# A change to a kernel

A Trainium2 kernel in Tile. Each change is traced through the code before it is run; then its result is given, and at the end why.

## The inputs

From the reference program:

~~~python
kernel_name = 'mk_decoder_postln_d4_seqx_r8_a9c818'
~~~

The reference program's inputs, by name, type and shape:

~~~text
x: float32 [16, 64, 128]
ctx_1024: float32 [16, 64, 128]
mask_BxSx1_ff1: float32 [16, 64, 1]
mask_BxS2_bk0: bool [16, 64]
mask_SxS2_bk1: bool [64, 64]
mask_Bx1xSxS2_ik1: int32 [16, 1, 64, 64]
L0_attn_Wq_w: float32 [128, 128]
L0_attn_Wq_b: float32 [128]
L0_attn_Wk_w: float32 [128, 128]
L0_attn_Wk_b: float32 [128]
L0_attn_Wv_w: float32 [128, 128]
L0_attn_Wv_b: float32 [128]
L0_attn_Wo_w: float32 [128, 128]
L0_attn_Wo_b: float32 [128]
L0_attn_Ww_w: float32 [16, 128]
L0_attn_Ww_b: float32 [16]
L0_attn_Wr_w: float32 [16, 128]
L0_attn_Wr_b: float32 [16]
L0_xattn_WQ: float32 [128, 128]
L0_xattn_bQ: float32 [128]
L0_xattn_WK: float32 [128, 128]
L0_xattn_bK: float32 [128]
L0_xattn_WV: float32 [128, 128]
L0_xattn_bV: float32 [128]
L0_xattn_WO: float32 [128, 128]
L0_xattn_bO: float32 [128]
L0_ffn_wqkv: float32 [2, 128, 1536]
L0_ffn_q_scale: float32 [2, 64]
L0_ffn_k_scale: float32 [2, 64]
L0_ffn_wo: float32 [2, 512, 128]
L0_ffn_ln_g: float32 [2, 128]
L0_ffn_ln_b: float32 [2, 128]
L0_ffn_w1: float32 [2, 128, 682]
L0_ffn_b1: float32 [2, 682]
L0_ffn_w2: float32 [2, 341, 128]
L0_ffn_b2: float32 [2, 128]
L1_attn_W_qkv: float32 [384, 128]
L1_xattn_Wq: float32 [128, 128]
L1_xattn_bq: float32 [128]
L1_xattn_Wk: float32 [128, 128]
L1_xattn_bk: float32 [128]
L1_xattn_Wv: float32 [128, 128]
L1_xattn_bv: float32 [128]
L1_xattn_Wo: float32 [128, 128]
L1_xattn_bo: float32 [128]
L1_ffn_scores: float32 [512, 8]
L1_ffn_expert_weights: float32 [512, 2]
L1_ffn_top_experts: int32 [512, 2]
L1_ffn_w1: float32 [128, 1024]
L1_ffn_w2: float32 [1024, 128]
L2_attn_W_in: float32 [128, 128]
L2_attn_b_in: float32 [128]
L2_attn_W_out: float32 [128, 128]
L2_attn_b_out: float32 [128]
L2_attn_decay: float32 []
L2_attn_mix: float32 []
L2_xattn_Wqkv: float32 [128, 384]
L2_xattn_bqkv: float32 [384]
L2_xattn_Wo: float32 [128, 128]
L2_xattn_bo: float32 [128]
L2_ffn_w_router: float32 [16, 128]
L2_ffn_gate_up_proj: float32 [16, 128, 512]
L2_ffn_down_proj: float32 [16, 256, 128]
L2_ffn_w_gate: float32 [256, 128]
L2_ffn_w_up: float32 [256, 128]
L2_ffn_w_down: float32 [128, 256]
L3_attn_W_q: float32 [128, 128]
L3_attn_W_k: float32 [128, 128]
L3_attn_W_v: float32 [128, 128]
L3_attn_W_o: float32 [128, 128]
L3_attn_b_o: float32 [128]
L3_attn_rel_emb: float32 [511, 8]
L3_xattn_Wq: float32 [128, 128]
L3_xattn_Wk: float32 [128, 128]
L3_xattn_Wv: float32 [128, 128]
L3_xattn_Wo: float32 [128, 128]
L3_ffn_Wg: float32 [8, 128]
L3_ffn_W1: float32 [8, 128, 512]
L3_ffn_b1: float32 [8, 512]
L3_ffn_W2: float32 [8, 512, 128]
L3_ffn_b2: float32 [8, 128]
~~~

## The kernel

This version passes the check below. Parts that the changes do not touch are left out, as marked.

~~~python
from contextlib import ExitStack
import numpy as np
import concourse.bacc as bacc
import concourse.bass as bass
import concourse.tile as tile
from concourse import mybir
from concourse._compat import with_exitstack
from concourse.bass_utils import run_bass_kernel_spmd
F32 = mybir.dt.float32
BF16 = mybir.dt.bfloat16
I32 = mybir.dt.int32
U8 = mybir.dt.uint8
AF = mybir.ActivationFunctionType
ALU = mybir.AluOpType
AX = mybir.AxisListType
PSUM = bass.MemoryType.PSUM
DRAM = bass.MemoryType.DRAM
P = 128
B, S, D = 16, 64, 128
N = B * S
HALF = 512
# ... lines 22 to 28 left out
        self.pool, self.shape, self.dtype, self.named = pool, shape, dtype, named
        self.name, self.real = named["name"], None
    def get(self):
        if self.real is None:
            self.real = self.pool.real().tile(self.shape, self.dtype, **self.named)
        return self.real
# ... lines 35 to 39 left out
    def __init__(self, room, at=None, ops=()):
# ... lines 41 to 43 left out
        self.at = at
# ... lines 45 to 57 left out
    def rearrange(self, pattern, **sizes):
        if self.done():
            return self.get().rearrange(pattern, **sizes)
        left, right = [
            [g.split() for g in side.replace("(", "|").replace(")", "|").split("|")]
            for side in pattern.split("->")
        ]
        groups = []
        for k, names in enumerate(left):
            groups += [names] if k % 2 else [[n] for n in names]
        dims = {}
        for names, size in zip(groups, self.at.shape):
            known = int(np.prod([sizes[n] for n in names if n in sizes]))
            free = [n for n in names if n not in sizes]
            for n in names:
                dims[n] = sizes.get(n)
            if free:
                dims[free[0]] = size // known
        flat = [n for names in groups for n in names]
        a = self.at.reshape([dims[n] for n in flat])
        out, order = [], []
        for k, names in enumerate(right):
            for g in [names] if k % 2 else [[n] for n in names]:
                out.append(int(np.prod([dims[n] for n in g])))
                order += g
        a = a.transpose([flat.index(n) for n in order]).reshape(out)
        return View(self.room, a, self.ops + (("rearrange", (pattern,), sizes),))
    def unsqueeze(self, axis):
        if self.done():
            return self.get().unsqueeze(axis)
        return View(self.room, np.expand_dims(self.at, axis), self.ops + (("unsqueeze", (axis,), {}),))
    def to_broadcast(self, shape):
        if self.done():
            return self.get().to_broadcast(shape)
        return View(
            self.room, np.broadcast_to(self.at, shape), self.ops + (("to_broadcast", (shape,), {}),)
        )
    def get(self):
        t = self.room.get()
        for name, args, named in self.ops:
            t = getattr(t, name)(*args, **named)
        return t
    def box(self):
        cols = int(np.prod(self.room.shape[1:]))
        low, high = int(self.at.flat[0]), int(self.at[tuple(n - 1 for n in self.at.shape)])
        last = self.at[(0,) + tuple(n - 1 for n in self.at.shape[1:])]
        return self.room.name, (low // cols, high // cols + 1, low % cols, int(last) % cols + 1)
class Pool:
    def __init__(self, script, name, bufs, open_now=None):
        self.script, self.name, self.bufs, self.now = script, name, bufs, open_now
    def real(self):
        return self.now
    def tile(self, shape, dtype, **named):
        kind = ((self.name, named.get("tag") or named["name"]), named.get("bufs") or self.bufs)
        if self.script.on:
            self.script.rooms[named["name"]] = kind
            return View(Room(self, shape, dtype, named))
        t = self.now.tile(shape, dtype, **named)
        self.script.rooms[t.tensor.name] = kind
        return t
# ... lines 118 to 124 left out
    return bass.IndirectOffsetOnAxis(ap=ap, axis=0)
# ... lines 126 to 142 left out
def _box(a):
# ... lines 144 to 148 left out
    if t is None:
        return None
    if not hasattr(a, "ap"):
        a = a[:]
    ap = [tuple(x) for x in a.ap]
    shape = [n for _, n in ap]
    if isinstance(t, bass.DRamTensorHandle):
        return None if t.name.startswith("in_") else (t.name, (0, 1, 0, 1), shape, a.dtype)
    row = ap[0][0] or 1
# ... lines 158 to 164 stand in the diff
        self.outs, self.ins = [], []
        self.then = named.pop("then", None)
        for k, a in enumerate(args):
# ... lines 168 to 170 left out
    def note(self, a, out):
        if isinstance(a, Late):
            self.note(a.view, out)
            if a.choice is not None:
# ... lines 175 to 191 left out
    def cost(self):
# ... lines 193 to 195 left out
        if self.engine == "tensor":
# ... lines 197 to 199 left out
            rows, width = still[2][0], int(np.prod(self.outs[0][2][1:]))
            cols = self.outs[0][2][0]
# ... lines 202 to 214 left out
        if ALU.pow in self.args or ALU.pow in self.named.values():
            return 0.4 + 0.155 * n
        if self.method == "tensor_scalar":
            return 0.25 + 0.9e-3 * n
        return 0.06 + (2.4e-3 if ALU.add in self.args else 2.05e-3) * n
class Watched:
    def __init__(self, engine, name, script):
        self._engine, self._name, self._script = engine, name, script
    def __getattr__(self, method):
        def call(*args, **named):
            if self._script.on:
# ... lines 226 to 231 stand in the diff
        return call
class Machine:
    def __init__(self, nc, script):
        self._nc = nc
        for e in ("tensor", "vector", "scalar", "gpsimd", "sync"):
            setattr(self, e, Watched(getattr(nc, e), e, script))
    def __getattr__(self, name):
        return getattr(self._nc, name)
class Node:
    def __init__(self, engine, first):
        self.engine, self.first, self.items = engine, first, []
        self.before, self.after, self.tiles = {}, [], {}
        self.cost, self.level, self.table, self.lead = 0.0, 0.0, None, 0.0
class Script:
    def __init__(self, tc):
# ... lines 247 to 252 stand in the diff
    def mark(self):
        self.marks.add(len(self.ops))
    def step(self, call, after, before, passed=()):
        self.steps.append((len(self.ops), call, set(after), set(before), passed))
    def in_bank(self, name):
        return name in self.rooms and self.rooms[name][0][0] == "pp"
    def pool_of(self, name):
        return self.rooms[name][0][0] if name in self.rooms else None
    def nodes(self):
        nodes, last, steps = [], {}, list(self.steps)
        walls = []
        for at, op in enumerate(self.ops):
            while steps and steps[0][0] <= at:
                _, call, ends, begins, passed = steps.pop(0)
# ... lines 267 to 292 left out
            for write, (name, box, *_) in sides:
                bank = self.in_bank(name)
# ... lines 295 to 318 left out
    def hold_rooms(self, nodes):
# ... lines 320 to 327 left out
        for tag, tiles in by_tag.items():
# ... lines 329 to 331 left out
            for old, new in zip(tiles, tiles[bufs:]):
                for u in users[new]:
                    if any(x in users[new] for x in u.before):
                        continue
                    for x in users[old]:
                        if x is not u:
                            u.before[x] = max(u.before.get(x, 0.0), 0.1 if x.engine != u.engine else 0.0)
        return {t: u for t, u in users.items() if self.in_bank(t)}
    def order(self, nodes):
        users = self.hold_rooms(nodes)
        for n in nodes:
            for b in n.before:
                b.after.append(n)
        for n in reversed(nodes):
            n.level = n.cost + max([a.level + a.before[n] for a in n.after] or [0.0])
# ... lines 347 to 353 stand in the diff
            opens.setdefault(u[0], []).append(t)
            waits.setdefault(u[0], set()).update(
                b for c in u for b in c.before if b.first < u[0].first
# ... lines 357 to 362 left out
        for n in nodes:
            free.setdefault(n.engine, 0.0)
            waiting.setdefault(n.engine, [])
            if not left[n]:
                waiting[n.engine].append(n)
# ... lines 368 to 381 left out
        while len(order) < len(nodes):
# ... lines 383 to 417 left out
            for a in n.after:
                left[a] -= 1
                ready[a] = max(ready[a], n.end + a.before[n])
                if not left[a]:
                    waiting[a.engine].append(a)
        return order
    def play(self):
        nodes = self.nodes()
        order = self.order(nodes)
        self.on = False
# ... lines 428 to 442 left out
class Kernel:
    def __init__(self, ctx, tc, dram, where):
        self.ctx, self.tc, self.dram, self.where = ctx, tc, dram, where
        self.script = Script(tc)
        self.nc = Machine(tc.nc, self.script)
        nc = self.nc
        self.keep = ctx.enter_context(tc.tile_pool(name="keep", bufs=1))
        self.xp = Pool(self.script, "xp", 2, ctx.enter_context(tc.tile_pool(name="xp", bufs=2)))
        self.lnp = Pool(self.script, "lnp", 2, ctx.enter_context(tc.tile_pool(name="lnp", bufs=2)))
        self.scratch = ctx.enter_context(tc.tile_pool(name="scratch", bufs=1, space=DRAM))
        self.tiles = {}
        self.local = ExitStack()
        self.lbp = Pool(
            self.script, "lbp", 2,
            self.local.enter_context(tc.tile_pool(name="lbp", bufs=2, side="right")),
        )
# ... lines 459 to 477 stand in the diff
                out=xt,
                in_=dram["x"][h * HALF : (h + 1) * HALF, :].rearrange("(a p) d -> p a d", p=P),
            )
            self.xt.append(xt)
        wide = dram["wide"]
        self.wide = self.keep.tile([P, wide.shape[1]], F32, tag="wide", name="wide")
        nc.sync.dma_start(
# ... lines 485 to 491 stand in the diff
        nc.gpsimd.memset(self.minus, -0.5)
        self.rows_in, self.rows_out = {}, {}
        for tag in ("sw", "tt"):
# ... lines 495 to 500 left out
        self.before = self.keep.tile([P, P], BF16, tag="before", name="before")
# ... lines 502 to 504 left out
    def load_small(self):
        nc, dram, keep = self.nc, self.dram, self.keep
        src = dram["mask_f"]
# ... lines 508 to 513 left out
        kp, am = dram["mask_kp"], dram["mask_am"]
        words = S // 4
        self.kp = self.lap.tile([P, 8, words], I32, tag="kp", name="kp")
        self.am = self.lap.tile([P, 2 * words], I32, tag="am", name="am")
        self.kt = self.lap.tile([P, 2], I32, tag="kt", name="kt")
        nc.sync.dma_start(out=self.kt, in_=dram["mask_kt"])
        for j in range(2):
            rows = slice(64 * j, 64 * j + 64)
# ... lines 522 to 527 left out
        for i, name in enumerate(("decay", "mix")):
            src = dram[name]
# ... lines 530 to 533 left out
    def load(self, *packs):
        for pack in packs:
            src = self.dram[pack]
            if pack in ("w0", "early", "w1", "w2", "local"):
                t = (self.lap if pack in ("w0", "early") else self.lbp).tile([P, src.shape[1]], F32, tag=pack, name=pack, bufs=1)
            else:
                pool = self.keep
                if pack in ("w9", "w10", "wt"):
                    pool = self.late
                elif pack in ("w5", "w7"):
                    pool = self.moe["sw"]
                t = pool.tile(
                    [P, src.shape[1]], F32, tag=pack, name=pack
                )
            self.nc.sync.dma_start(out=t, in_=src)
            self.tiles[pack] = t
    def g(self, name):
        pack, at, width = self.where[name]
        return self.tiles[pack][:, at : at + width]
# ... lines 553 to 727 stand in the diff
        nc.sync.dma_start(out=rest, in_=src.rearrange("a b -> (a b)").rearrange("(p n) -> p n", n=n))
        part = self.keep.tile([P, 3, n], BF16, tag=f"{tag}_part", name=f"{tag}_part")
        for i in range(3):
            nc.vector.tensor_copy(part[:, i, :], rest)
            if i < 2:
                nc.vector.tensor_tensor(rest, rest, part[:, i, :], ALU.subtract)
        mem = self.scratch.tile([3, width], BF16, tag=f"{tag}_mem", name=f"{tag}_mem")
        nc.sync.dma_start(out=mem.rearrange("c (p n) -> p c n", n=n), in_=part)
        return mem
    def pick(self, hot, left, falling, mx, cut, E, tag):
# ... lines 738 to 742 left out
        first = cut(4)
        nc.vector.tensor_reduce(first, eq, AX.X, ALU.max)
        nc.vector.tensor_tensor(hot, eq, first.unsqueeze(2).to_broadcast([P, 4, E]), ALU.is_equal)
    def route(self, h, tag, E, top, wr):
        nc, wp = self.nc, self.wp
        nm, K = f"{tag}{h}", 4 * top
        x, xt = self.x[h], self.xt[h]
        room = wp.tile([P, 1024], F32, tag=f"q4{h}", name=f"{nm}_small", bufs=1)
        at = [0]
# ... lines 752 to 756 left out
        ps = self.bank([P, 4, E], f"{nm}_pl")
# ... lines 758 to 777 left out
        pp = self.bank([P, 5, E], f"{nm}_pp")
        nc.tensor.matmul(pp, self.before, every, start=True, stop=False)
# ... lines 780 to 808 left out
        nc.vector.tensor_tensor_scan(end, self.g("one")[:, 0:E], nt, 0.0, ALU.mult, ALU.add)
# ... lines 810 to 854 left out
        nc.vector.tensor_scalar(values[:, 0, :, :], mine, self.g("row"), None, ALU.mult)
# ... lines 856 to 861 left out
        T = 7 if fixed else 15
# ... lines 863 to 895 left out
        nc, wp, nm = self.nc, self.wp, f"{tag}{h}"
        u0, k = units[0], len(units)
        rows = wp.tile([P, 2, D], F32, tag=f"ao{h}", name=f"{nm}_rows{u0}")
# ... lines 899 to 907 left out
            nc.tensor.transpose(pr[:, a, 0:n], rows[0:n, a, :], self.g("ident")[0:n, 0:n])
# ... lines 909 to 912 left out
        group, tc = f"{tag}{h}_back", self.tc
# ... lines 914 to 933 left out
        nc, wp, tag, E = self.nc, self.wp, "sw", 16
        nm, x, xt = f"sw{h}", self.x[h], self.xt[h]
        owner, index, _, _ = yield from self.route(h, tag, E, 1, "sw_wr")
# ... lines 937 to 949 left out
        ps = self.bank([P, 4, D], f"{nm}_ps")
        for i in range(4):
            self.group(ps[:, i, :], [(hid[:, f, bass.ts(i, P)], dn[:, f, :]) for f in range(2)])
        base = self.lnp.tile([P, 4, D], F32, tag=f"base{h}", name=f"base_{nm}", bufs=1)
# ... lines 954 to 957 left out
        ident = self.g("ident")
# ... lines 959 to 1026 left out
        stats = self.stats_of(h, nm)
# ... lines 1028 to 1033 left out
        nc, wp, tag, E = self.nc, self.wp, "tt", 8
# ... lines 1035 to 1042 left out
        w1, w2 = self.tt_w1, self.tt_w2.rearrange("p e c m -> p (e c m)")
# ... lines 1044 to 1074 left out
        stats = self.stats_of(h, nm)
# ... lines 1076 to 1092 left out
        nc, dram = self.nc, self.dram
# ... lines 1094 to 1105 left out
        nc, dram = self.nc, self.dram
        self.tt_w1 = self.moe["tt"].tile([P, 8 * HALF], F32, tag="w1", name="tt_w1")
        self.tt_w2 = self.moe["tt"].tile([P, 8, 4, D], F32, tag="w2", name="tt_w2")
# ... lines 1109 to 1117 left out
        self.tt_b1s = self.moe["tt"].tile([3, 8 * HALF], BF16, tag="b1", name="tt_b1s")
        self.tt_b2s = self.moe["tt"].tile([3, 8 * D], BF16, tag="b2", name="tt_b2s")
        nc.sync.dma_start(out=self.tt_b1s, in_=self.tt_b1)
        nc.sync.dma_start(out=self.tt_b2s, in_=self.tt_b2)
    def open_work(self):
        tc = self.tc
        self.stage = ExitStack()
        enter = self.stage.enter_context
        self.wp = Pool(self.script, "wp", 2, enter(tc.tile_pool(name="wp", bufs=2)))
        self.pp = Pool(self.script, "pp", 1, enter(tc.tile_pool(name="pp", bufs=1, space=PSUM)))
# ... lines 1128 to 1130 left out
            self.tc.tile_pool(name=f"moe_{name}", bufs=1, side="right")
# ... lines 1132 to 1134 left out
    def bank(self, shape, name, tag="t", bufs=2):
        return self.pp.tile(shape, F32, tag=tag, name=name, bufs=bufs)
    def two(self, name):
        return self.pp.tile([P, 2, HALF], F32, tag="s", name=name, bufs=3)
# ... lines 1139 to 1149 left out
        self.script.lead = 0.0
# ... lines 1151 to 1163 left out
        hs = self.wp.tile([P, 8, S], F32, tag=f"hs{h}", name=name, bufs=1)
# ... lines 1165 to 1170 left out
        ps = self.bank([P, HALF], name)
        for i in range(4):
            self.nc.tensor.transpose(ps[:, bass.ts(i, P)], src[:, i, :], self.g("ident"))
        return ps
    def norm(self, h, y, stats, tag):
        nc = self.nc
        st, mv, rstd = stats
# ... lines 1178 to 1180 left out
        xt = self.xp.tile([P, 4, D], F32, tag=f"xt{h}", name=f"xt_{tag}{h}")
# ... lines 1182 to 1185 left out
        self.xt[h] = xt
    def end(self, h, y, stats, tag, to="x"):
# ... lines 1188 to 1190 left out
        ps = self.turn(self.xt[h], f"px_{tag}{h}")
# ... lines 1192 to 1197 left out
    def whole(self, h, ps, base, tag, to="x"):
        nc = self.nc
        y = self.new_y(tag, h)
        stats = self.stats_of(h, tag)
        nc.vector.tensor_tensor(y, ps, base, ALU.add)
        for i in range(4):
            nc.vector.bn_stats(stats[0][:, i, 0, :], y[:, i, :])
        self.end(h, y, stats, tag, to)
    def add_bias(self, h, name, tag):
        t = self.lnp.tile([P, 4, D], F32, tag=f"base{h}", name=f"base_{tag}{h}", bufs=1)
        self.nc.gpsimd.tensor_tensor(
            t, self.xt[h], self.outs[name].unsqueeze(1).to_broadcast([P, 4, D]), ALU.add
        )
        return t
    def out_bias(self, tag, has_v):
# ... lines 1213 to 1219 left out
        ps = self.bank([P, D], f"{tag}_bvo")
# ... lines 1221 to 1223 left out
                start=par == 0, stop=par == 1,
            )
        nc.vector.tensor_tensor(out, ps, bo, ALU.add)
# ... lines 1227 to 1239 stand in the diff
        nc.vector.tensor_copy(am, self.am.bitcast(U8))
        nc.vector.tensor_copy(kt, self.kt.bitcast(U8))
        mp = keep.tile([P, 8, S], BF16, tag="mp", name="mp")
# ... lines 1243 to 1249 stand in the diff
            am[:, 1, :].unsqueeze(1).to_broadcast([P, 8, S]),
            ALU.max,
        )
# ... lines 1253 to 1259 stand in the diff
            mz.append(t)
        ca = []
        for i, name in enumerate(("causal", "causalT")):
            t = keep.tile([P, 1, S], BF16, tag=name, name=f"{name}_b")
            nc.vector.tensor_copy(t[:, 0, :], self.g(name))
            ca.append(t)
        self.mask_of = {"xa0": (mo, mo), "xa2": (mp, mpT), "xa3": tuple(mz), "lb": tuple(ca)}
    def small(self):
        nc, keep = self.nc, self.keep
        for name, width in (("ident", P), ("sel32", 2 * S), ("sel64", 2 * S), ("delta", 4)):
            t = keep.tile([P, width], BF16, tag=f"{name}_b", name=f"{name}_b")
            nc.vector.tensor_copy(t, self.g(name))
            setattr(self, f"{name}_b", t)
        self.causal_b = keep.tile([P, S], BF16, tag="causal_b", name="causal_b")
        nc.vector.tensor_copy(self.causal_b, self.g("causal"))
        self.neg = [[], []]
        for h in range(2):
            for n in range(3):
                t = keep.tile([P, P], BF16, tag=f"neg{h}{n}", name=f"neg{h}{n}")
                nc.gpsimd.memset(t, 0.0)
                self.neg[h].append(t)
        self.neg_at = [0, 0]
    def turned_max(self, h, mx, groups, name):
# ... lines 1283 to 1285 left out
        cols = neg.rearrange("p (g r) -> p g r", g=groups)
        nc.vector.tensor_copy(cols[:, :, 0:8], mx)
        nc.vector.tensor_tensor(cols[:, :, 8:16], mx, cols[:, :, 0:8], ALU.subtract)
        ps = self.bank([P, P], f"{name}_pm")
        nc.tensor.matmul(ps, neg, self.ident_b, start=True, stop=True)
# ... lines 1291 to 1300 left out
    def attention(self, h, tag, hd, scale, kv=None, bias=False, mask=None, by_token=False, to="x"):
        nc = self.nc
        heads, per, wide = D // hd, 32 // hd, hd + 1
        pairs = 8 // per
        units = 4 // pairs
        width = per * S
        T = pairs * P
        wp = self.wp
        kv = self.x[h] if kv is None else kv
        qk = []
        for n, src in (("k", kv), ("q", self.x[h])):
# ... lines 1312 to 1325 left out
        ps = self.bank([P, 4, D], f"{tag}_pv{h}")
# ... lines 1327 to 1341 left out
        stats = self.stats_of(h, tag)
# ... lines 1343 to 1441 left out
                nc.tensor.transpose(ps[:, pr, :], ao[:, pr, :], self.g("ident"))
# ... lines 1443 to 1477 left out
        for _ in range(3):
# ... lines 1479 to 1492 left out
        nc, wp = self.nc, self.wp
        tag, hd, heads, per, wide, pairs = "at3", 8, 16, 4, 9, 2
        width = per * S
        row = 16 * S
        T = pairs * P
# ... lines 1498 to 1560 left out
        base = self.add_bias(h, tag, tag)
        y = self.new_y(tag, h)
        stats = self.stats_of(h, tag)
# ... lines 1564 to 1663 left out
                nc.tensor.transpose(ps[:, pr, :], ao[:, pr, :], self.g("ident"))
# ... lines 1665 to 1689 left out
        wp, lw = self.wp, self.lbw
        def room(pool, tag, shape, name, bufs=1):
# ... lines 1692 to 1694 left out
        flat = [P, 8 * 2 * 65]
        own = [
            {"t1": e[0], "t2": e[2], "rq": room(wp, f"q4{h}", [P, 4, 2 * P], "rq0"),
             "rk": room(wp, f"k4{h}", [P, 4, 2 * P], "rk0"), "vv": room(wp, f"v{h}", flat, "vv0")},
            {"t1": e[1], "t2": room(lw, f"t2{h}", big, "t2"), "rq": room(lw, f"rq{h}", [P, 4, 2 * P], "rq1"),
             "rk": room(lw, f"rk{h}", [P, 4, 2 * P], "rk1"), "vv": room(lw, f"vv{h}", flat, "vv1")},
        ]
# ... lines 1702 to 1742 left out
    def local_layer(self, h, u, l, own, hs, xtok, last=None):
# ... lines 1744 to 1941 left out
        W = 2 * P
# ... lines 1943 to 1977 left out
    def sorted_ffn(self, h):
# ... lines 1979 to 2007 left out
        stats = self.stats_of(h, "sf")
# ... lines 2009 to 2015 left out
    def recurrence(self, h):
# ... lines 2017 to 2028 left out
        base = self.add_bias(h, "rc", "rc")
        yield
        st = wp.tile([P, HALF], F32, tag=f"hs{h}", name=f"rc_st{h}", bufs=1)
# ... lines 2032 to 2034 left out
        po = self.bank([P, 4, D], f"rc_po{h}")
        for i in range(4):
            self.group(po[:, i, :], [(st[:, bass.ts(i, P)], self.g("rc_wout"))])
        self.whole(h, po, base, "rc")
# ... lines 2039 to 2045 stand in the diff
        self.outs["at3"] = self.spread("at3_bo")
        sc = self.scalars
# ... lines 2048 to 2050 left out
        nc.sync.dma_start(out=ew, in_=self.dram["ew"].rearrange("(a p) k -> p a k", p=P))
# ... lines 2052 to 2068 left out
    def first(self, h):
# ... lines 2070 to 2082 left out
        yield from self.attention(h, "xa2", 4, 0.5, c, True, m["xa2"])
        yield from self.switch_ffn(h)
    def third(self, h, out):
# ... lines 2086 to 2091 stand in the diff
            self.tc.tile_pool(name="late", bufs=1, side="right")
        )
        self.open_moe("sw")
    def next_experts(self):
# ... lines 2096 to 2114 stand in the diff
        self.load_switch()
        self.prepare_late()
        self.drive(self.second(0), self.second(1))
        self.drive(self.relative_attention(0), self.relative_attention(1))
        self.script.step(self.next_experts, ("moe_sw",), ("moe_tt",), ("at3_mem",))
        self.load_top2()
        self.drive(self.third(0, out), self.third(1, out))
        self.script.play()
        self.close_work()
        self.moe_stack.close()
@with_exitstack
def decoder(ctx: ExitStack, tc: tile.TileContext, dram, where, out):
    Kernel(ctx, tc, dram, where).run(out)
def _constants():
    f = np.float32
    p = np.arange(P)
    c = {"ident": np.eye(P, dtype=f), "one": np.ones((P, P), f)}
# ... lines 2132 to 2138 stand in the diff
        rows = (p % n < 16)[:, None] & ((p % 8 // 4)[:, None] == np.arange(2)[None, :])
        c[f"sel{n}"] = np.repeat(rows, S, axis=1).astype(f)
    c["delta"] = ((p % 4)[:, None] == np.arange(4)[None, :]).astype(f)
    c["later"] = ((p[:, None] == p[None, :] - 1) & (p % S != 0)[None, :]).astype(f)
    c["upper"] = (p[:, None] < p[None, :]).astype(f)
    c["falling"] = np.tile(np.arange(16, 0, -1, dtype=f), (P, 1))
    for tag, edges, starts, steps in (
        ("sw", [128 * u for u in range(8)] + [1024 + 64 * u for u in range(8)], 64 * np.arange(7), 64 * np.arange(1, 8)),
        ("tt", [128 * u for u in range(16)], 128 * np.arange(15), 128 * np.arange(4)),
    ):
        edges = np.array(edges, dtype=f)
        widths = np.concatenate([edges[:1], edges[1:] - edges[:-1]])
        for name, v in (("edges", edges), ("widths", widths), ("starts", starts), ("steps", steps)):
            c[f"{tag}_{name}"] = np.tile(v.astype(f), (P, 1))
# ... lines 2153 to 2160 left out
    half = np.arange(0, d, 2, dtype=f)
    freqs = t[:, None] * (f(1.0) / f(10000.0) ** (half / f(d)))[None, :]
    freqs = np.concatenate([freqs, freqs], -1)
    base = (half + f(0.4 * d)) / f(1.4 * d)
    scale = base[None, :] ** ((t - S // 2) / f(32))[:, None]
    scale = np.concatenate([scale, scale], -1)
# ... lines 2167 to 2172 left out
def _layout(a):
    packs, where = {}, {}
# ... lines 2175 to 2186 left out
    def col(v):
        return rows_of(v.reshape(-1, 1))
    def by_parity(w, hd):
        m = w.shape[1]
        out = np.zeros((D // hd // 2, 2, hd, 2, 2, m), w.dtype)
        for par in range(2):
            for j in range(2):
                out[:, j, :, par, j, :] = w.reshape(-1, 2, hd, m)[:, par]
        return out.reshape(P, 4 * m)
    def bias_by_parity(v, hd):
# ... lines 2197 to 2208 stand in the diff
        "L0a_br": col(np.repeat(a["L0_attn_Wr_b"], 8)),
        "mask_q": a["mask_BxSx1_ff1"].reshape(8, P).T,
    }
    spreads = {"L0a_bo": a["L0_attn_Wo_b"].reshape(1, -1)}
    rows = {
        "L0a_bkvw": np.concatenate(
            [a["L0_attn_Wk_b"], a["L0_attn_Wv_b"], a["L0_attn_Ww_b"]]
        ).reshape(1, -1)
# ... lines 2217 to 2317 left out
~~~

## The check

Each version is built for the chip and then run in the instruction-level simulator with its race detector on. The run must end, and the outputs must be finite and agree with the reference within bounds. A version can fail by a data race, a semaphore race, a deadlock, NaN or inf, wrong values, a read of memory that it has not written, or a refusal by the build. The simulator fills memory that was never written with NaN and refuses most reads of bytes that still belong to an earlier tile. Tile gives a tile its slot at its first write; tiles of one tag take their slots in the order in which the code first writes them, while other ready work may be reordered; a deadlock over slots is found when the kernel is built.

## Change 1, to the kernel above

~~~diff
--- before.py
+++ after.py
@@ -158,7 +158,7 @@
     part, col = divmod(a.offset, row) if row > 1 else (0, a.offset)
     high = col + sum(s * (n - 1) for s, n in ap[1:]) + 1
     return t.name, (part, part + ap[0][1], col, high), shape, a.dtype
-TABLES = {AF.Exp: 1, AF.Gelu: 2, AF.Gelu_apprx_tanh: 2, AF.Tanh: 1}
+TABLES = {AF.Sqrt: 3, AF.Exp: 1, AF.Gelu: 2, AF.Gelu_apprx_tanh: 2, AF.Tanh: 1}
 class Op:
     def __init__(self, engine, method, args, named):
         self.engine, self.method, self.args, self.named = engine, method, args, named
@@ -226,6 +226,8 @@
                 self._script.ops.append(Op(self._name, method, args, named))
                 self._script.ops[-1].lead = self._script.lead
                 return None
+            if method == "dma_start":
+                self._script.loaded(named["out"])
             return getattr(self._engine, method)(
                 *map(real, args), **{k: real(a) for k, a in named.items()}
             )
@@ -247,6 +249,13 @@
         self.tc, self.nc, self.on = tc, tc.nc, False
         self.ops, self.rooms, self.marks, self.steps = [], {}, set(), []
         self.lead = 0.0
+        self.arrive, self.issued, self.moved = {}, 0.7, 2.0
+    def loaded(self, out):
+        self.issued += 0.5
+        size = 4.0 * float(np.prod([n for _, n in out.ap] if hasattr(out, "ap") else out.shape))
+        self.moved = max(self.moved, self.issued + 1.0) + size / 330e3
+        t = out.tensor.name
+        self.arrive[t] = max(self.arrive.get(t, 0.0), self.moved + 2.0)
     def start(self):
         self.on = True
         self.ops, self.marks, self.steps = [], set(), []
@@ -347,7 +356,7 @@
         for n in nodes:
             n.level += n.lead
         left = {n: len(n.before) for n in nodes}
-        ready = {n: 0.0 for n in nodes}
+        ready = {n: max([self.arrive.get(t, 0.0) for t in n.tiles] or [0.0]) for n in nodes}
         todo = {t: len(u) for t, u in users.items()}
         opens, waits = {}, {}
         for t, u in users.items():
@@ -459,19 +468,23 @@
         self.late = Pool(self.script, "late", 1)
         self.moe = {n: Pool(self.script, f"moe_{n}", 1) for n in ("sw", "tt")}
         self.early = ExitStack()
-        self.lap = self.early.enter_context(tc.tile_pool(name="lap", bufs=1, side="right"))
-        self.x, self.xt = [], []
-        for h in range(2):
-            x = self.xp.tile([P, HALF], F32, tag=f"x{h}", name=f"x_in{h}", bufs=1)
-            nc.sync.dma_start(out=x, in_=dram["xT"][:, bass.ts(h, HALF)])
-            self.x.append(x)
-        self.load("cols", "w0")
-        self.load("const", "early")
+        self.lap = Pool(
+            self.script, "lap", 1,
+            self.early.enter_context(tc.tile_pool(name="lap", bufs=1, side="right")),
+        )
+        self.x, self.xt = [None, None], []
+        self.xb = self.lap.tile([P, N], F32, tag="xb", name="x_in")
+        nc.sync.dma_start(out=self.xb, in_=dram["xT"])
+        self.load("w0", "cols")
         rows = dram["rows"]
-        self.rows = self.lap.tile([1, rows.shape[1]], F32, tag="rows", name="rows")
-        nc.sync.dma_start(out=self.rows, in_=rows)
+        self.kvw_bias = self.lap.tile([P, rows.shape[1]], F32, tag="rows", name="rows")
+        nc.sync.dma_start(
+            out=self.kvw_bias, in_=bass.AP(rows.tensor, rows.offset, [[0, P], [1, rows.shape[1]]])
+        )
+        self.load("early", "const")
         self.ctxT = self.keep.tile([P, N], F32, tag="ctxT", name="ctxT")
         nc.sync.dma_start(out=self.ctxT, in_=dram["ctxT"])
+        self.load("w1")
         for h in range(2):
             xt = self.xp.tile([P, 4, D], F32, tag=f"xt{h}", name=f"xt_in{h}")
             nc.sync.dma_start(
@@ -485,7 +498,7 @@
             out=self.wide, in_=bass.AP(wide.tensor, wide.offset, [[0, P], [1, wide.shape[1]]])
         )
         self.load_small()
-        self.load("w1", "local", "w2", "w3", "w4", "w6")
+        self.load("local", "w2", "w3", "w4", "w6")
         self.eps = self.keep.tile([P, 1], F32, tag="eps", name="eps")
         nc.gpsimd.memset(self.eps, EPS)
         self.minus = self.keep.tile([P, 1], F32, tag="minus", name="minus")
@@ -553,175 +566,117 @@
     def spread(self, name):
         _, at, width = self.where[name]
         return self.wide[:, at : at + width]
-    def xcat(self, t):
-        return self.x[t // 8][:, (t % 8) * S : (t % 8) * S + S]
-    def row(self, name):
-        _, at, width = self.where[name]
-        return self.rows[:, at : at + width]
-    def psum(self, pool, name, tag="t"):
-        return pool.tile([P, HALF], F32, tag=tag, name=name)
     def group(self, out, pairs):
         for n, (lhsT, rhs) in enumerate(pairs):
             self.nc.tensor.matmul(out, lhsT, rhs, start=n == 0, stop=n == len(pairs) - 1)
-    def bias_rows(self, out, name):
-        ones = self.g("one")[0:1, : out.shape[0]]
-        self.nc.tensor.matmul(out, ones, self.row(name), start=False, stop=True)
-    def base(self, bias, tag):
-        if bias is None:
-            return self.xt
-        out = []
-        for h in range(2):
-            t = self.lnp.tile([P, 4, D], F32, tag=f"base{h}", name=f"base_{tag}{h}", bufs=1)
-            self.nc.gpsimd.tensor_tensor(
-                t, self.xt[h], self.spread(bias).unsqueeze(1).to_broadcast([P, 4, D]), ALU.add
-            )
-            out.append(t)
-        return out
-    def close(self, pool, h, y, tag):
-        nc = self.nc
-        stats = self.lnp.tile([P, 4, 6], F32, tag=f"stats{h}", name=f"stats_{tag}{h}")
-        mv = self.lnp.tile([P, 4, 2], F32, tag=f"mv{h}", name=f"mv_{tag}{h}")
-        rstd = self.lnp.tile([P, 4], F32, tag=f"rstd{h}", name=f"rstd_{tag}{h}")
-        xt = self.xp.tile([P, 4, D], F32, tag=f"xt{h}", name=f"xt_{tag}{h}")
-        for i in range(4):
-            nc.vector.bn_stats(stats[:, i, :], y[:, i, :])
-        for i in range(4):
-            nc.vector.bn_aggr(mv[:, i, :], stats[:, i, :])
-        nc.gpsimd.tensor_tensor(
-            rstd, mv[:, :, 1], self.eps.to_broadcast([P, 4]), ALU.add
-        )
-        nc.gpsimd.tensor_tensor(rstd, rstd, self.minus.to_broadcast([P, 4]), ALU.pow)
-        for i in range(4):
-            nc.vector.tensor_scalar(
-                xt[:, i, :], y[:, i, :], mv[:, i, 0:1], rstd[:, i : i + 1], ALU.subtract, ALU.mult
-            )
-        self.xt[h] = xt
-        if tag == "tt":
-            return
-        ps = self.psum(pool, f"px_{tag}{h}")
-        for i in range(4):
-            nc.tensor.transpose(ps[:, bass.ts(i, P)], xt[:, i, :], self.g("ident"))
-        x = self.xp.tile([P, HALF], F32, tag=f"x{h}", name=f"x_{tag}{h}", bufs=1)
-        nc.scalar.copy(x, ps)
-        self.x[h] = x
-    def project(self, pool, h, w, src, tag):
-        ps = pool.tile([P, 4, D], F32, tag="t", name=f"po_{tag}{h}")
-        for i in range(4):
-            at = h * HALF + i * P
-            self.group(ps[:, i, :], [(src[:, at : at + P], w)])
-        return ps
     def new_y(self, tag, h):
         return self.xp.tile([P, 4, D], F32, tag=f"y{h}", name=f"y_{tag}{h}", bufs=1)
-    def project_close(self, pool, w, src, bias, tag):
-        base = self.base(bias, tag)
-        for h in range(2):
-            ps = self.project(pool, h, w, src, tag)
-            y = self.new_y(tag, h)
-            self.nc.vector.tensor_tensor(y, ps, base[h], ALU.add)
-            self.close(pool, h, y, tag)
-    def unit_rows(self, work, pool, t, blocks, tag):
-        nc = self.nc
-        for h in range(2):
-            c = bass.ts(h, HALF)
-            sq = work.tile([P, HALF], F32, tag="usq", name=f"usq_{tag}{h}")
-            nc.scalar.activation(sq, t[:, c], AF.Square)
-            ss = self.psum(pool, f"uss_{tag}{h}")
-            self.group(ss, [(blocks, sq)])
-            nrm = work.tile([P, HALF], F32, tag="usq", name=f"unrm_{tag}{h}")
-            nc.scalar.activation(nrm, ss, AF.Sqrt)
-            nc.vector.tensor_scalar(nrm, nrm, 1e-12, None, ALU.max)
-            nc.vector.reciprocal(nrm, nrm)
-            nc.gpsimd.tensor_tensor(t[:, c], t[:, c], nrm, ALU.mult)
     def linear_attention(self):
-        nc, tc, x = self.nc, self.tc, list(self.x)
-        with (
-            tc.tile_pool(name="la", bufs=2) as work,
-            tc.tile_pool(name="la1", bufs=1) as one,
-            tc.tile_pool(name="la_t", bufs=4, space=PSUM) as pt,
-            tc.tile_pool(name="la_a", bufs=1, space=PSUM) as pa,
-            tc.tile_pool(name="la_o", bufs=2, space=PSUM) as po,
-        ):
-            q = one.tile([P, N], F32, name="la_q")
-            r = one.tile([P, N], F32, name="la_r")
-            for h in range(2):
-                c = bass.ts(h, HALF)
-                ps = self.psum(pt, f"la_pq{h}")
-                self.group(ps, [(self.g("L0a_wq"), x[h])])
-                nc.scalar.activation(q[:, c], ps, AF.Identity, bias=self.g("L0a_bq"))
-                ps = self.psum(pt, f"la_pr{h}")
-                self.group(ps, [(self.g("L0a_wr"), x[h])])
-                nc.scalar.activation(r[:, c], ps, AF.Sigmoid, bias=self.g("L0a_br"))
-            self.unit_rows(work, pt, q, self.g("blk8"), "la")
-            q_sb = q.rearrange("p (s b) -> p s b", b=S)
-            r_bs = r.rearrange("p (s b) -> p b s", b=S)
-            x_sb = [t.rearrange("p (s b) -> p s b", b=S) for t in x]
-            att = one.tile([P, N], F32, name="la_att")
-            att_bs = att.rearrange("p (s b) -> p b s", b=S)
-            blk8 = self.g("blk8")
-            out = None
-            for gr in range(8):
-                xg = work.tile([P, P], F32, tag="xg", name=f"la_xg{gr}")
-                for h in range(2):
-                    nc.gpsimd.tensor_copy(
-                        xg.rearrange("p (s b) -> p s b", b=8)[:, 8 * h : 8 * h + 8, :],
-                        x_sb[h][:, :, gr * 8 : gr * 8 + 8],
+        nc, lap, wp = self.nc, self.lap, self.wp
+        xb, blk8, par2 = self.xb, self.g("blk8"), self.g("par2")
+        half = lap.tile([P, 1], F32, tag="half", name="la_half")
+        nc.gpsimd.tensor_scalar(half, self.g("L0a_br"), 0.5, 1.0, ALU.mult, ALU.mult)
+        turns = lambda t: t.rearrange("p a (b s) -> p a b s", s=B)
+        kvs, vms, scale = [], [], []
+        for u in range(2):
+            kv = lap.tile([P, 4, 272], F32, tag=f"kv{u}", name=f"la_kv{u}")
+            for a in range(2):
+                ps = self.two(f"la_kvw{u}{a}")
+                for i in range(2):
+                    gr = 4 * u + 2 * a + i
+                    nc.tensor.matmul(
+                        ps[:, i, 0:272], xb[:, bass.ts(gr, P)], self.g("L0a_kvw"), start=True, stop=True
                     )
-                kvw = self.psum(pt, f"la_kvw{gr}")
-                nc.tensor.matmul(kvw[:, :272], xg, self.g("L0a_kvw"), start=True, stop=False)
-                self.bias_rows(kvw[:, :272], "L0a_bkvw")
-                ksq = work.tile([P, 16, 8], F32, tag="ksq", name=f"la_ksq{gr}")
-                k3 = kvw[:, 0:128].rearrange("p (h d) -> p h d", d=8)
-                v3 = kvw[:, 128:256].rearrange("p (h d) -> p h d", d=8)
-                nc.scalar.activation(ksq, k3, AF.Square)
-                kn = work.tile([P, 16], F32, tag="kn", name=f"la_kn{gr}")
-                nc.vector.tensor_reduce(kn, ksq, AX.X, ALU.add)
-                nc.scalar.activation(kn, kn, AF.Sqrt)
-                nc.vector.tensor_scalar(kn, kn, 1e-12, None, ALU.max)
-                nc.vector.reciprocal(kn, kn)
-                ku = work.tile([P, 16, 8], F32, tag="ku", name=f"la_ku{gr}")
                 nc.vector.tensor_tensor(
-                    ku, k3, kn.unsqueeze(2).to_broadcast([P, 16, 8]), ALU.mult
+                    kv[:, 2 * a : 2 * a + 2, :], ps[:, :, 0:272],
+                    self.kvw_bias.unsqueeze(1).to_broadcast([P, 2, 272]), ALU.add,
                 )
-                w = work.tile([P, 16], F32, tag="w", name=f"la_w{gr}")
-                nc.scalar.activation(w, kvw[:, 256:272], AF.Sigmoid)
-                vw = work.tile([P, 16, 8], F32, tag="vw", name=f"la_vw{gr}")
-                nc.vector.tensor_tensor(
-                    vw, v3, w.unsqueeze(2).to_broadcast([P, 16, 8]), ALU.mult
-                )
-                vm = work.tile([P, 8, P], F32, tag="vm", name=f"la_vm{gr}")
-                nc.gpsimd.tensor_tensor(
-                    vm,
-                    vw.rearrange("p h d -> p (h d)").unsqueeze(1).to_broadcast([P, 8, P]),
-                    self.g("pos8").unsqueeze(2).to_broadcast([P, 8, P]),
-                    ALU.mult,
-                )
-                a = pa.tile([P, 8, P], F32, tag="a", name=f"la_a{gr}")
+            sq = lap.tile([P, 4, P], F32, tag="ksq", name=f"la_ksq{u}")
+            nc.scalar.activation(sq, kv[:, :, 0:P], AF.Square)
+            kn = lap.tile([P, 4, 16], F32, tag=f"kn{u}", name=f"la_kn{u}")
+            nc.vector.tensor_reduce(
+                kn.rearrange("p g n -> p (g n)"),
+                sq.rearrange("p g (n d) -> p (g n) d", d=8), AX.X, ALU.add,
+            )
+            w = lap.tile([P, 4, 16], F32, tag=f"th{u}", name=f"la_w{u}")
+            nc.scalar.activation(w, kv[:, :, 256:272], AF.Tanh, scale=0.5)
+            kvs.append(kv)
+            scale.append((kn, w))
+        both = self.two("la_pq")
+        for i in range(2):
+            nc.tensor.matmul(both[:, i, :], self.g("L0a_wq"), xb[:, bass.ts(i, HALF)], start=True, stop=True)
+        q = wp.tile([P, 2, HALF], F32, tag="e1", name="la_q", bufs=3)
+        nc.scalar.activation(q, both, AF.Identity, bias=self.g("L0a_bq"))
+        qs = wp.tile([P, 2, HALF], F32, tag="e1", name="la_qs", bufs=3)
+        nc.scalar.activation(qs, q, AF.Square)
+        both = self.two("la_pr")
+        for i in range(2):
+            nc.tensor.matmul(both[:, i, :], self.g("L0a_wr"), xb[:, bass.ts(i, HALF)], start=True, stop=True)
+        f = wp.tile([P, 2, HALF], F32, tag="e1", name="la_f", bufs=3)
+        nc.scalar.activation(f, both, AF.Tanh, bias=half, scale=0.5)
+        both = self.two("la_ss")
+        for i in range(2):
+            nc.tensor.matmul(both[:, i, :], blk8, qs[:, i, :], start=True, stop=True)
+        for kn, w in scale:
+            nc.scalar.activation(kn, kn, AF.Sqrt, scale=4.0)
+        nc.scalar.activation(qs, both, AF.Sqrt, scale=4.0)
+        for u, (kn, w) in enumerate(scale):
+            nc.vector.tensor_scalar(kn, kn, 2e-12, None, ALU.max)
+            nc.vector.reciprocal(kn, kn)
+            nc.vector.scalar_tensor_tensor(kn, w, 1.0, kn, ALU.add, ALU.mult)
+            c = lap.tile([P, 2, 4, 16], F32, tag=f"c{u}", name=f"la_c{u}")
+            for i in range(2):
+                nc.vector.tensor_scalar(c[:, i, :, :], kn, par2[:, i : i + 1], None, ALU.mult)
+            for g in range(4):
+                vm = lap.tile([P, 2, P], F32, tag="vm", name=f"la_vm{u}{g}", bufs=3)
                 for i in range(2):
+                    nc.gpsimd.tensor_tensor(
+                        vm[:, i, :].rearrange("p (n d) -> p n d", d=8),
+                        kvs[u][:, g, P : 2 * P].rearrange("p (n d) -> p n d", d=8),
+                        c[:, i, g, :].unsqueeze(2).to_broadcast([P, 16, 8]), ALU.mult,
+                    )
+                vms.append(vm)
+        nc.vector.tensor_scalar(qs, qs, 2e-12, None, ALU.max)
+        nc.vector.reciprocal(qs, qs)
+        nc.vector.scalar_tensor_tensor(f, f, 1.0, qs, ALU.add, ALU.mult)
+        att = [lap.tile([P, 8, S], F32, tag=f"att{h}", name=f"la_att{h}") for h in range(2)]
+        spare = ("q41", "k41", "q40")
+        for u in range(2):
+            out = self.bank([P, 32, B], f"la_o{u}")
+            for g in range(4):
+                gr = 4 * u + g
+                a = self.pp.tile([P, 8, P], F32, tag="s", name=f"la_a{gr}", bufs=3)
+                for j in (0, 2, 1, 3):
+                    rows = slice(32 * j, 32 * j + 32)
                     nc.tensor.matmul(
-                        a[:, 4 * i : 4 * i + 4, :],
-                        ku.rearrange("p h d -> p (h d)"),
-                        vm[:, 4 * i : 4 * i + 4, :],
-                        start=True,
-                        stop=True,
+                        a[:, 2 * j : 2 * j + 2, :], kvs[u][rows, g, 0:P], vms[gr][rows, :, :],
+                        start=True, stop=True,
                     )
-                am = work.tile([P, 8, P], F32, tag="am", name=f"la_am{gr}")
-                nc.vector.tensor_tensor(
-                    am, a, blk8.unsqueeze(1).to_broadcast([P, 8, P]), ALU.mult
-                )
-                if gr % 4 == 0:
-                    out = po.tile([P, 32, 16], F32, tag="o", name=f"la_o{gr}")
-                qg = work.tile([P, 8, 16], F32, tag="qg", name=f"la_qg{gr}")
-                nc.gpsimd.tensor_copy(
-                    qg.rearrange("p b s -> p s b"), q_sb[:, :, gr * 8 : gr * 8 + 8]
-                )
+                am = wp.tile([P, 8, P], F32, tag=spare[gr % 3], name=f"la_am{gr}", bufs=1)
+                nc.vector.tensor_tensor(am, a, blk8.unsqueeze(1).to_broadcast([P, 8, P]), ALU.mult)
+                self.script.mark()
                 for b in range(8):
                     nc.tensor.matmul(
-                        out[:, (gr % 4) * 8 + b, :], am[:, b, :], qg[:, b, :], start=True, stop=True
+                        out[:, g * 8 + b, :], am[:, b, :], turns(q)[:, u, g * 8 + b, :],
+                        start=True, stop=True,
                     )
-                if gr % 4 == 3:
-                    at = slice((gr // 4) * 32, (gr // 4) * 32 + 32)
-                    nc.vector.tensor_tensor(att_bs[:, at, :], out, r_bs[:, at, :], ALU.mult)
-            self.project_close(pt, self.g("L0a_wo"), att, "L0a_bo", "la")
+                self.script.mark()
+            for h in range(2):
+                own = slice(8 * h, 8 * h + 8)
+                nc.vector.tensor_tensor(
+                    att[h][:, :, 32 * u : 32 * u + 32].rearrange("p s b -> p b s"),
+                    out[:, :, own], turns(f)[:, u, :, own], ALU.mult,
+                )
+        for h in range(2):
+            base = self.add_bias(h, "la", "la")
+            po = self.bank([P, 4, D], f"po_la{h}")
+            flat = att[h].rearrange("p s b -> p (s b)")
+            for i in range(4):
+                nc.tensor.matmul(
+                    po[:, i, :], flat[:, bass.ts(i, P)], self.g("L0a_wo"), start=True, stop=True
+                )
+            self.whole(h, po, base, "la")
+            self.script.mark()
     def exact_rows(self, src, width, tag):
         nc, n = self.nc, width // P
         rest = self.keep.tile([P, n], F32, tag=f"{tag}_rest", name=f"{tag}_rest")
@@ -1227,13 +1182,13 @@
         return out
     def masks(self):
         nc, keep = self.nc, self.keep
-        o = self.wp.tile([P, 8, S], F32, tag="qf0", name="mo_f", bufs=1)
+        o = self.lap.tile([P, 8, S], F32, tag="mf", name="mo_f", bufs=2)
         mq = self.g("mask_q").unsqueeze(2).to_broadcast([P, 8, S])
         nc.vector.tensor_tensor(o, self.mk, mq, ALU.mult)
         nc.vector.tensor_scalar(o, o, 0.0, 1.0, ALU.is_gt, ALU.subtract)
         mo = keep.tile([P, 8, S], BF16, tag="mo", name="mo")
         nc.vector.tensor_scalar(mo, o, BIG, None, ALU.mult)
-        kp = self.wp.tile([P, 8, S], F32, tag="kf0", name="kp_f", bufs=1)
+        kp = self.lap.tile([P, 8, S], F32, tag="mf", name="kp_f", bufs=2)
         am = keep.tile([P, 2, S], F32, tag="amf", name="am_f")
         kt = keep.tile([P, 8], F32, tag="ktf", name="kt_f")
         nc.vector.tensor_copy(kp, self.kp.bitcast(U8))
@@ -1243,7 +1198,7 @@
         mpT = keep.tile([P, 8, S], BF16, tag="mpT", name="mpT")
         nc.vector.tensor_tensor(kp, kp, am[:, 0, :].unsqueeze(1).to_broadcast([P, 8, S]), ALU.max)
         nc.vector.tensor_scalar(mp, kp, -BIG, None, ALU.mult)
-        ko = self.wp.tile([P, 8, S], F32, tag="kf1", name="kpT_f", bufs=1)
+        ko = self.lap.tile([P, 8, S], F32, tag="mf", name="kpT_f", bufs=2)
         nc.vector.tensor_tensor(
             ko,
             kt.unsqueeze(2).to_broadcast([P, 8, S]),
@@ -1253,7 +1208,7 @@
         nc.vector.tensor_scalar(mpT, ko, -BIG, None, ALU.mult)
         mz = []
         for i, name in enumerate(("mask_i", "mask_iT")):
-            src = self.wp.tile([P, 8, S], I32, tag=f"hs{i}", name=f"raw{i}", bufs=1)
+            src = self.lap.tile([P, 8, S], I32, tag="mf", name=f"raw{i}", bufs=2)
             nc.sync.dma_start(out=src, in_=self.dram[name].rearrange("(a p) k -> p a k", p=P))
             t = keep.tile([P, 8, S], BF16, tag=f"mz{i}", name=f"mz{i}")
             nc.vector.tensor_scalar(t, src, 0.0, -BIG, ALU.is_equal, ALU.mult)
@@ -2039,7 +1994,6 @@
         yield
     def prepare(self):
         nc, keep = self.nc, self.keep
-        self.outs = {}
         for tag in ("xa0", "xa1"):
             self.outs[tag] = self.out_bias(tag, True)
         self.outs["rc"] = self.spread("rc_bout")
@@ -2086,6 +2040,9 @@
         c = self.ctxT[:, h * HALF : (h + 1) * HALF]
         yield from self.attention(h, "xa3", 8, 8.0**-0.5, c, False, self.mask_of["xa3"])
         yield from self.top2_ffn(h, out)
+    def open_local(self):
+        self.early.close()
+        self.lbw.now = self.local.enter_context(self.tc.tile_pool(name="lbw", bufs=2, side="right"))
     def turn_over(self):
         self.local.close()
         self.late.now = self.ctx.enter_context(
@@ -2096,19 +2053,17 @@
         self.moe_stack.close()
         self.open_moe("tt")
     def run(self, out):
+        self.open_work()
+        self.lbw = Pool(self.script, "lbw", 2)
+        self.outs = {"la": self.spread("L0a_bo")}
+        self.hs = [None, None]
+        self.script.start()
         self.linear_attention()
-        self.open_work()
+        self.small()
         self.masks()
-        self.small()
-        self.early.close()
-        self.lbw = Pool(
-            self.script, "lbw", 2,
-            self.local.enter_context(self.tc.tile_pool(name="lbw", bufs=2, side="right")),
-        )
         self.prepare()
         self.rotary_tables()
-        self.hs = [None, None]
-        self.script.start()
+        self.script.step(self.open_local, ("lap",), ("lbw",))
         self.drive(self.first(0), self.first(1))
         self.script.step(self.turn_over, ("lbp", "lbw"), ("late", "moe_sw"))
         self.load("w5", "w7", "w9", "w10", "wt")
@@ -2132,7 +2087,7 @@
     c["blk8"] = (p[:, None] // 8 == p[None, :] // 8).astype(f)
     for hd in (8, 4):
         c[f"hm{hd}"] = ((p % 32)[:, None] // hd == np.arange(32 // hd)[None, :]).astype(f)
-    c["pos8"] = (p[:, None] % 8 == np.arange(8)[None, :]).astype(f)
+    c["par2"] = (p[:, None] // 16 % 2 == np.arange(2)[None, :]).astype(f)
     c["causal"] = np.where(np.arange(S)[None, :] > (p % S)[:, None], -BIG, 0.0).astype(f)
     c["causalT"] = np.where(np.arange(S)[None, :] < (p % S)[:, None], -BIG, 0.0).astype(f)
     for n in (32, 64):
@@ -2197,12 +2152,12 @@
         return by_parity(v.reshape(D, 1), hd).reshape(P, 2, 2)[:, :, 0] * 1
     const = _constants()
     local = {k: const.pop(k) for k in list(const) if k[:3] in ("cos", "sin") or k == "later"}
-    first = ("blk8", "pos8", "sel32", "sel64", "causalT", "delta")
+    first = ("blk8", "par2", "sel32", "sel64", "causalT", "delta")
     pack("early", {k: const.pop(k) for k in first})
     pack("const", const)
     pack("local", local)
     packs["x"] = a["x"].reshape(N, D)
-    packs["xT"] = np.ascontiguousarray(a["x"].reshape(N, D).T)
+    packs["xT"] = np.ascontiguousarray(a["x"].transpose(2, 1, 0).reshape(D, N))
     packs["ctxT"] = np.ascontiguousarray(a["ctx_1024"].reshape(N, D).T)
     cols = {
         "L0a_bq": col(a["L0_attn_Wq_b"]),
~~~

### Trace

1. The hunks in order.
- `TABLES` gains `AF.Sqrt: 3`, a scheduling cost only.
- `Watched` calls `loaded`, which estimates DMA arrival times; `ready` in `order` starts from them.
- `lap` becomes a `Pool`. `x_in0/1` become one `xb` [128,1024]. `rows` is broadcast to 128 partitions as `kvw_bias`, and the loads are reordered.
- Old helpers go. `linear_attention` is rewritten inside the script, on tags `s`, `t`, `e1`, `q41/k41/q40` and new `lap` tags.
- `masks` moves its temporaries to `lap` tag `mf`, two buffers.
- `self.outs` moves to `run`. `open_local` becomes a step, and the script starts earlier.
- `pos8` becomes `par2`, and `xT` gets the order (d, s, b).

2. Does the new column order match its readers? `a["x"].transpose(2, 1, 0)` puts position s and batch b at column 16s+b. Group `gr` takes columns 128gr to 128gr+127, so partition p of the projection is 16·(position in group)+batch. `par2` is `p // 16 % 2 == i`: rows 32j to 32j+31 hold positions 2j and 2j+1, and i selects one. `a[:, 2 * j : 2 * j + 2, :]` then receives positions 2j and 2j+1. For gr=0, j=3 this writes positions 6 and 7. The layout agrees.

3. Is the second product indexed alike? `turns(q)[:, u, g * 8 + b, :]` is position 32u+8g+b with 16 batches: first u=0,g=0,b=0 is 0, a middle u=0,g=3,b=7 is 31, and last u=1,g=3,b=7 is 63. `out` is 32×16 fp32, 2048 bytes, one bank. `att[h]` stores eight batches by 64 positions; flattened, its column is 64·batch+position, the row order of `xt`. The halves are `own = slice(8 * h, 8 * h + 8)`. All of `att` is written before the output projection reads it.

4. Is the algebra the old one? `half` is br/2, so `f` = tanh((z+br)/2), and (f+1)/2 is the sigmoid. `Sqrt` with `scale=4.0` gives 2|q|, and the clamp 2e-12 doubles too. `(f + 1) * qs` is therefore sigmoid/|q|. For k, `kn` becomes sigmoid(w)/|k| and is carried by v instead of k. q stays unnormalised and its norm is applied to the output; the norm is per head of eight rows, which `blk8` sums. The result is equal up to rounding.

5. Bias: `kvw_bias` is broadcast against [128,2,272]. The printed `rows` entry has 128+128+16 = 272 columns. The end of that dictionary is left out, but the removed code read `rows` only through `L0a_bkvw`. The zero-step DMA source has the form used for `wide`.

6. Can the eight `vm` tiles on three slots stall? In code order each `u` writes four before their readers. `hold_rooms` makes the fourth tile's first user wait for users of the first, and `play` emits the computed order. vm3 needs `la_a0`'s matmuls, which need vm0, `kvs[0]` and an `s` slot. `la_a0` is the eighth `s` tile in code order; the readers of the `s` tiles before it do not need vm3. No cycle appears. The node-grouping lines are left out; `self.script.mark()` separates the `out` matmuls from the next `a`.

7. `e1` has three slots for `la_q`, `la_qs`, `la_f`, exactly three tiles, all written before use. `s` takes 3×2 banks and `t` two, eight in all. `spare` tags take 8×128×4 = 4096 bytes, the same as route's 1024 fp32.

8. `mf`: mo_f slot 0, kp_f slot 1, kpT_f slot 0 after `mo` is made, raw0 slot 1 after `mp`, raw1 slot 0 after `mpT`. Each is written whole before it is read.

9. Do the row tiles collide? `for j in (0, 2, 1, 3)` uses 32-row tiles. `a` is 4096 bytes, so j=0 and j=1 write bank 0, and j=2 and j=3 bank 1. The Trainium skill's PSUM page says different row tiles must not write one bank at the same time and that software must see to it. Within `a` only queue order stands between j=0 and j=1, with one j=2 matmul between. On silicon these could overlap. The interleave alternates banks, so neighbours never share one: 0,1,0,1. At the next group, j=3 of the former `a` and j=0 of the next lie in different tiles. No printed line closes the j=0/j=1 pair fully; whether the check treats non-adjacent row tiles as unordered is not shown. The values are safe in issue order: each matmul is `start=True, stop=True`, with disjoint columns and nothing accumulated, so cleared bits cost nothing.

10. Engine legality: the gpsimd operands, `half`, `vm`, `kvs` and `c` among them, are all SBUF. Vector instructions reading PSUM have one PSUM input. The stationary and moving slices share `rows`, starting at 0, 32, 64 or 96.

11. Is `lap` freed safely? `self.script.step(self.open_local, ("lap",), ("lbw",))` names it as finished and `lbw` as beginning. `Pool.tile` records real tiles in `rooms`, so `kp`, `am`, `xb` and `early` count as `lap`. `early` holds blk8, par2, sel32, sel64, causalT, delta; printed readers are `linear_attention`, `masks` and `small`, all before the step. On the right side `lap` sits above `lbp`, so closing it and opening `lbw` keeps stack order.

12. Names: `self.x` starts as None and is set by `end` through `whole` before `first` reads it. `outs["la"]` exists before `add_bias`; `prepare` adds `xa0`, `xa1`, `rc` and `at3`. `loaded` uses `named["out"]`; printed DMAs all name `out`. The SBUF total cannot be formed, since pool contents are left out; the new `lap` tiles are small and `lbw` later takes that place.

13. Weighing: layout, algebra, slots and lifetimes close on printed lines. The riskiest access is the pair of row tiles per bank in `a`, a possible bank conflict; `for j in (0, 2, 1, 3)` is what keeps adjacent writes apart, and that separation is only partial. A pass is the likelier forecast, with a bank conflict as the main alternative.

Verdict before the run: it passes the check (chance of passing: 60 in 100).

### Result

The version failed with a data race.

~~~text
PsumBankConflict: PSUM bank conflict (core 0): PE WRITE(la_a0_258) and the earlier PE WRITE(la_a0_258) both use PSUM bank 0, partitions 0-31, and nothing orders them: the earlier instruction is PE instruction #18 and engine PE is only synchronized with PE instructions through #8. PSUM collision: two Tensor Engine matmuls from different row tiles (stationary operands at SBUF partitions 0 and 32, tiling mode 32x128) write the same PSUM bank quadrant (partitions 0-127 and 0-127) without ordering. The PE array runs different row tiles of one tiling mode concurrently; on trn2 this is NRT error 1004 (PSUM_COLLISION) at 4 or more fp32 columns per matmul and silently wrong sums at 1-2 columns.
Prior Instruction I-259 :  PE Matmult wait:S[Pool_49]>=18 out=[dt.float32@la_a0_258_set:[[1024, 128], [1, 256]]] in=[dt.float32@la_vm00_249_set:[[256, 32], [1, 256]], dt.float32@la_kv0_203_set:[[1088, 32], [1, 128]]] start_tensor_calc=True stop_tensor_calc=True tile_size=(32, 128) tile_position=(0, 0) 
Current Instruction I-261 :  PE Matmult out=[dt.float32@la_a0_258_set+256:[[1024, 128], [1, 256]]] in=[dt.float32@la_vm00_249_set+8192:[[256, 32], [1, 256]], dt.float32@la_kv0_203_set+34816:[[1088, 32], [1, 128]]] start_tensor_calc=True stop_tensor_calc=True tile_size=(32, 128) tile_position=(32, 0) 
~~~

## Trying a fix

Step 9 found the pair; its doubt was whether one matmul between them is enough. The run says it is not: I-259 (PE #18, rows from 0) and I-261 (rows from 32, output at column 256) both write bank 0 of `la_a0_258`, with PE synchronized only through #8. I-259's wait on the Pool semaphore orders nothing between them.

~~~diff
--- before.py
+++ after.py
@@ -647,8 +647,9 @@
                 gr = 4 * u + g
                 a = self.pp.tile([P, 8, P], F32, tag="s", name=f"la_a{gr}", bufs=3)
-                for j in (0, 2, 1, 3):
+                parts = [(2 * (g // 2) + k % 2, 2 * (g % 2) + k // 2) for k in range(4)]
+                for k, (pg, j) in enumerate(parts):
                     rows = slice(32 * j, 32 * j + 32)
                     nc.tensor.matmul(
-                        a[:, 2 * j : 2 * j + 2, :], kvs[u][rows, g, 0:P], vms[gr][rows, :, :],
+                        a[:, 2 * k : 2 * k + 2, :], kvs[u][rows, pg, 0:P], vms[4 * u + pg][rows, :, :],
                         start=True, stop=True,
                     )
@@ -657,6 +658,8 @@
                 self.script.mark()
                 for b in range(8):
+                    pg, j = parts[b // 2]
+                    pos = 8 * pg + 2 * j + b % 2
                     nc.tensor.matmul(
-                        out[:, g * 8 + b, :], am[:, b, :], turns(q)[:, u, g * 8 + b, :],
+                        out[:, pos, :], am[:, b, :], turns(q)[:, u, pos, :],
                         start=True, stop=True,
                     )
~~~

Each bank of `a` now takes one row tile only, from two groups; a reused slot waits for the `am` read, which waited for the old matmuls. Every position 0 to 31 of `out` is still written once per `u`, and tile sizes and counts stay. `vm` 3 now waits for `la_a0` and `la_a1`, which need only `vm` 0 and 1, so three slots suffice. The main risk is a later fault in the rewritten schedule that this early stop hid. Chance of passing: 70 in 100.

The patched version passed the check.

By the indices of the patch every bank of `a` takes one row tile, and the run shows no conflict and right values at the permuted positions; the patched version was not run on a chip. It cures the fault and keeps the 32-row matmuls. In exchange, neighbouring matmuls into one `a` share a row tile in two of three steps, and `la_a0` waits for two `vm` tiles. The j=2 and j=3 pair in the other bank is mended too.

## Why change 1 failed

The deciding rule, in the Trainium skill's PSUM page, is that different row tiles of the array may not write one bank at the same time, and that software must order them; disjoint columns do not help. Before the change each product into `a` took all 128 partitions of `ku` and `vm`, with `pos8` masking the positions, so there were no row tiles to collide. A chip can be harmed: the page gives error 1004 at four or more columns for such writes, and these matmuls write 256 (not run).

The trace in hindsight. Step 9 went wrong. It computed the shared bank correctly and cited the rule, then left it at "No printed line closes the j=0/j=1 pair fully" and fell back on "The values are safe in issue order". That took alternating banks and disjoint columns for protection. The PSUM page reports the error for different row tiles in one bank and quadrant, and an interleaved matmul is not a wait: the skill's TensorE page starts packed tiles about 4 ns apart, so a 256-column matmul can still be running when the next but one starts. Step 13 then called the separation "only partial" and still forecast a pass.

Steps 2, 3, 6 and 8 hold, and so does the bank count of step 7. The trace named no second fault, and the patched version showed none.

To carry over. When a matmul is split by rows into slices, of 32 rows for example, list the bank and quadrants of each output beside the start partition of its stationary operand: two different row tiles of one tiling mode writing one bank in the same quadrant need an ordering beyond the TensorE queue, and interleaving another bank's matmul gives none.
